# A change to a kernel

A Trainium2 kernel in raw Bass. Each change is traced through the code before it is run; then its result is given, and at the end why.

## The inputs

The reference program's inputs, by name, type and shape:

~~~text
x: float32 [16, 256, 256]
ctx_768: float32 [16, 120, 192]
mask_BxS_bf1: bool [16, 256]
mask_BxS2_bf1: bool [16, 120]
L0_xattn_Wq: float32 [256, 512]
L0_xattn_Wk: float32 [192, 512]
L0_xattn_Wv: float32 [192, 512]
L0_xattn_Wo: float32 [512, 256]
L0_xattn_bo: float32 [256]
L0_ffn_weight: float32 [256, 256]
L0_ffn_bias: float32 [256]
L1_xattn_w_q: float32 [256, 256]
L1_xattn_b_q: float32 [256]
L1_xattn_w_k: float32 [192, 256]
L1_xattn_b_k: float32 [256]
L1_xattn_w_v: float32 [192, 256]
L1_xattn_b_v: float32 [256]
L1_xattn_w_o: float32 [256, 256]
L1_xattn_b_o: float32 [256]
L1_ffn_gate_w: float32 [16, 256]
L1_ffn_expert_w: float32 [16, 256, 256]
L1_ffn_expert_b: float32 [16, 256]
L2_xattn_Wq: float32 [256, 1024]
L2_xattn_Wk: float32 [192, 1024]
L2_xattn_Wv: float32 [192, 1024]
L2_xattn_Wout: float32 [1024, 256]
L2_xattn_bout: float32 [256]
L2_ffn_ternary_weight: int32 [256, 256]
L2_ffn_bias: float32 [256]
L2_ffn_act_scale: float32 []
L3_xattn_Wq: float32 [256, 128]
L3_xattn_Wk: float32 [192, 128]
L3_xattn_Wv: float32 [192, 256]
L3_xattn_W_film_in: float32 [256, 512]
L3_xattn_b_film_in: float32 [512]
L3_xattn_W_film_out: float32 [256, 512]
L3_xattn_b_film_out: float32 [512]
L3_xattn_g_norm_in: float32 [256]
L3_xattn_b_norm_in: float32 [256]
L3_xattn_g_norm_out: float32 [256]
L3_xattn_b_norm_out: float32 [256]
L3_xattn_g_ffn: float32 [256]
L3_xattn_b_ffn: float32 [256]
L3_xattn_W1: float32 [256, 1024]
L3_xattn_b1: float32 [1024]
L3_xattn_W2: float32 [1024, 256]
L3_xattn_b2: float32 [256]
L3_xattn_log_dt: float32 [256]
L3_xattn_A_re: float32 [256, 64]
L3_xattn_A_im: float32 [256, 64]
L3_xattn_C_re: float32 [256, 64]
L3_xattn_C_im: float32 [256, 64]
L3_xattn_D_skip: float32 [256]
L3_xattn_mod_gate: float32 []
L3_ffn_Wr: float32 [8, 256]
L3_ffn_Wqkv: float32 [8, 256, 384]
L3_ffn_Wo: float32 [8, 128, 256]
~~~

## The kernel

This version passes the check below. Parts that the changes do not touch are left out, as marked.

~~~python
from contextlib import ExitStack
import numpy as np
import concourse.bass as bass
from concourse import mybir
F32 = mybir.dt.float32
BF16 = mybir.dt.bfloat16
F32R = mybir.dt.float32r
I32 = mybir.dt.int32
U32 = mybir.dt.uint32
U8 = mybir.dt.uint8
ALU = mybir.AluOpType
ACT = mybir.ActivationFunctionType
AX = mybir.AxisListType
P = 128
B, S, D = 16, 256, 256
NCTX, DC = 120, 192
LANES = S // P
TILES = B * LANES
DK = D // P
CP = DC // 2
# ... lines 21 to 24 left out
        self.sem, self.base = sem, 0
    def count(self, n):
        return self.base + n + 1
class Chain:
    def __init__(self, eng, sem):
        self.eng, self.sem, self.n = eng, sem, 0
    def restart(self):
        if self.n:
            self.eng.sem_clear(self.sem)
        self.n = 0
    def restart_always(self):
        self.eng.sem_clear(self.sem)
        self.n = 0
    def link(self, instruction):
        self.n += 1
        instruction.then_inc(self.sem, 1)
        self.eng.wait_ge(self.sem, self.n)
def program(nc, io, out, stages):
    with ExitStack() as ctx:
        whole = Whole(nc, io, ctx)
        load_x(nc, whole)
        held, held_for_one = ctx.enter_context(ExitStack()), ctx.enter_context(ExitStack())
        for lifetime, stage in stages:
# ... lines 48 to 59 left out
class Whole:
    def __init__(self, nc, io, ctx):
        self.nc, self.io = nc, io
        self.x_res = ctx.enter_context(nc.sbuf_tensor("x_res", [P, TILES + 1, D], F32))
        self.ident = ctx.enter_context(nc.sbuf_tensor("ident", [P, P], F32))
        self.ident16 = ctx.enter_context(nc.sbuf_tensor("ident16", [P, P], BF16))
        self.ones = ctx.enter_context(nc.sbuf_tensor("ones", [P, P], F32))
# ... lines 67 to 71 left out
        self.psum = ctx.enter_context(nc.psum_tensor("psum", [P, 8, 512], F32))
        self.counters = {}
        self.held = {}
        self.ctx = ctx
        self.chains = {e: ctx.enter_context(nc.semaphore(f"{e}_chain")) for e in ("dve", "pool", "act")}
    def counter(self, name):
        if name not in self.counters:
            self.counters[name] = Counter(self.ctx.enter_context(self.nc.semaphore(name)))
        return self.counters[name]
    def lane(self, s):
        return self.psum[:, 4 * s:4 * s + 4, :]
    def advance(self, **events):
        for name, n in events.items():
            self.counters[name].base += n
# ... lines 86 to 88 left out
def load_x(nc, w):
    loaded = w.counter("inputs_loaded")
    for name in LOOKED_BACK:
        w.counter(name).base = HEAD_START
    with nc.Block() as block:
        @block.sync
        def _(sp):
            for name in LOOKED_BACK:
                sp.sem_inc(w.counter(name).sem, HEAD_START)
            x_tiles = w.io["x"].rearrange("b (l p) d -> p (b l) d", p=P)
            step = TILES // 4
            for c in range(4):
                sp.dma_start(w.x_res[:, c * step:(c + 1) * step, :],
                             x_tiles[:, c * step:(c + 1) * step, :]).then_inc(loaded.sem, 16)
            sp.dma_start(w.ident[:, :], w.io["ident"]).then_inc(loaded.sem, 16)
            sp.wait_ge(loaded.sem, 16 * 5)
        @block.vector
        def _(dve):
            dve.memset(w.ones[:, :], 1.0)
            dve.memset(w.x_res[:, TILES, :], 0.0)
            dve.memset(w.neg_half[:, :], -0.5)
            dve.memset(w.eps[:, :], LN_EPS)
            dve.wait_ge(loaded.sem, 16 * 5)
            dve.tensor_copy(w.ident16[:, :], w.ident[:, :])
    loaded.base += 16 * 5
def store_x(nc, w, out):
    stored = w.counter("output_stored")
    with nc.Block() as block:
        @block.sync
        def _(sp):
            out_tiles = out.rearrange("b (l p) d -> p (b l) d", p=P)
            step = TILES // 4
            for c in range(4):
                sp.dma_start(out_tiles[:, c * step:(c + 1) * step, :],
                             w.x_res[:, c * step:(c + 1) * step, :]).then_inc(stored.sem, 16)
            sp.wait_ge(stored.sem, 16 * 4)
def layernorm_stats(dve, w, chain, u, s):
    chain.link(dve.bn_stats(w.stats[:, s, :], w.x_res[:, u, :]))
    dve.bn_aggr(w.mean_var[:, s, :], w.stats[:, s, :]).then_inc(w.counter("stats_ready").sem, 1)
def layernorm_rstd(pool, w, chain, u, s):
    pool.wait_ge(w.counter("stats_ready").sem, w.counter("stats_ready").count(u))
    chain.link(pool.tensor_tensor(w.rstd[:, s:s + 1], w.mean_var[:, s, 1:2], w.eps[:, 0:1], ALU.add))
    pool.tensor_tensor(w.rstd[:, s:s + 1], w.rstd[:, s:s + 1], w.neg_half[:, 0:1],
                       ALU.pow).then_inc(w.counter("rstd_ready").sem, 1)
def layernorm_apply(dve, w, xn, u, s):
    dve.wait_ge(w.counter("rstd_ready").sem, w.counter("rstd_ready").count(u))
    return dve.tensor_scalar(xn, w.x_res[:, u, :], w.mean_var[:, s, 0:1], w.rstd[:, s:s + 1],
                             ALU.subtract, ALU.mult)
def transpose_tile(pe, w, xn, bank, ident):
# ... lines 138 to 143 stand in the diff
    parts = inner // P
    per = P // pad
    scale = float(dim) ** -0.5
    def prefetch(nc, w, ctx):
        io = w.io
        def sb(name, shape, dt=F32):
            return ctx.enter_context(nc.sbuf_tensor(f"{tag}_{name}", shape, dt))
        wq = sb("wq", [P, DK, inner])
        wk = sb("wk", [CP, 2, inner])
        wv = sb("wv", [CP, 2, inner])
        wo = sb("wo", [P, parts, D])
        bo = sb("bo", [2, D])
        ctx_t = sb("ctx_t", [CP, 2, B, NCTX])
        bq = sb("bq", [P, parts])
        bk = sb("bk", [P, parts])
        bv = sb("bv", [2, inner])
        padded = pad != dim
        biased = q_b is not None
        cleared = w.counter("weights_cleared")
        loaded = w.counter(f"{tag}_weights_loaded")
        loads = []
        if padded:
            for k in range(DK):
                loads.append((wq[:, k, :].rearrange("p (h e) -> p h e", e=pad)[:, :, 0:dim],
                              io[q_w][k * P:(k + 1) * P, :].rearrange("p (h e) -> p h e", e=dim)))
            for k in range(2):
                for dst, src in ((wk, io[k_w]), (wv, io[v_w])):
                    loads.append((dst[:, k, :].rearrange("p (h e) -> p h e", e=pad)[:, :, 0:dim],
                                  src[k * CP:(k + 1) * CP, :].rearrange("p (h e) -> p h e", e=dim)))
            for r in range(per):
                loads.append((wo[r * pad:r * pad + dim, :, :],
                              io[o_w].rearrange("(k r e) n -> r e k n", r=per, e=dim)[r]))
        else:
            loads.append((wq[:, :, :], io[q_w].rearrange("(k p) n -> p k n", p=P)))
            loads.append((wk[:, :, :], io[k_w].rearrange("(k p) n -> p k n", p=CP)))
            loads.append((wv[:, :, :], io[v_w].rearrange("(k p) n -> p k n", p=CP)))
            loads.append((wo[:, :, :], io[o_w].rearrange("(k p) n -> p k n", p=P)))
# ... lines 181 to 190 left out
        with nc.allow_non_contiguous_dma(reason="padded weights"), nc.Block() as block:
            @block.sync
            def _(sp):
                if padded:
                    sp.wait_ge(cleared.sem, cleared.count(0))
                for dst, src in loads:
                    sp.dma_start(dst, src).then_inc(loaded.sem, 16)
            @block.gpsimd
            def _(pool):
                if padded:
                    for t in (wq, wk, wv, wo):
                        pool.memset(t[:, :, :], 0.0)
                    for t in (bq, bk):
                        pool.memset(t[:, :], 0.0)
                    pool.memset(bv[:, :], 0.0).then_inc(cleared.sem, 1)
        if padded:
            cleared.base += 1
        w.held[tag] = (wq, wk, wv, wo, bo, ctx_t, bq, bk, bv, 16 * len(loads))
    def stage(nc, w, ctx):
        def sb(name, shape, dt=F32):
            return ctx.enter_context(nc.sbuf_tensor(f"{tag}_{name}", shape, dt))
        wq, wk, wv, wo, bo, ctx_t, bq, bk, bv, all_loaded = w.held[tag]
        loaded = w.counter(f"{tag}_weights_loaded")
        biased = q_b is not None
        bo_high = sb("bo_high", [2, D], F32R)
        bo_parts = sb("bo_parts", [2, D], F32R)
        bv_high = sb("bv_high", [2, inner], F32R)
        bv_parts = sb("bv_parts", [2, inner], F32R)
        is_low = sb("is_low", [2, 1])
        ones_r = sb("ones_r", [2, P], F32R)
        ctx_b = sb("ctx_b", [CP, 2, NCTX])
        k_t = sb("k_t", [P, parts, NCTX])
        v = sb("v", [NCTX, inner])
        xn = sb("xn", [P, LANES, D])
        xn_t = sb("xn_t", [P, DK, P])
        q_t = sb("q_t", [P, parts, P])
        top = sb("top", [P, per, parts])
        total = sb("total", [P, per, parts])
        prob = sb("prob", [P, LANES, per, parts, NCTX])
        prob_t = sb("prob_t", [NCTX, per, parts, P])
        attn_t = sb("attn_t", [P, parts, P])
        sig = w.counter
        ctx_copied, k_psum, k_ready, v_psum, v_ready = (
            sig(n) for n in ("ctx_copied", "k_psum", "k_ready", "v_psum", "v_ready"))
        xn_ready, xn_t_psum, xn_t_ready = sig("xn_ready"), sig("xn_t_psum"), sig("xn_t_ready")
        q_psum, q_ready = sig("q_psum"), sig("q_ready")
        scores_psum, shifted, exped = sig("scores_psum"), sig("shifted"), sig("exped")
        normalised, rows_split = sig("normalised"), sig("rows_split")
        prob_t_psum, prob_t_ready = sig("prob_t_psum"), sig("prob_t_ready")
        attn_psum, attn_ready = sig("attn_psum"), sig("attn_ready")
        out_psum, x_updated = sig("out_psum"), sig("x_updated")
        scores = w.psum[:, 0:per, 0:parts * NCTX].rearrange("p r (k j) -> p r k j", j=NCTX)
        softmax_is_long = per > 2
        def turns(eng, turn):
            def some(t):
                return lambda ahead: 0 <= t + ahead < TILES
# ... lines 247 to 253 left out
        with nc.Block() as block:
            @block.gpsimd
            def _(pool):
                chain = Chain(pool, w.chains["pool"])
                pool.wait_ge(loaded.sem, all_loaded)
                def turn(t, s, batch, exists):
# ... lines 260 to 263 left out
                    if s == 0 and exists(2):
                        if exists(0):
                            pool.wait_ge(v_psum.sem, v_psum.count(batch))
                        pool.tensor_copy(ctx_b[:, :, :], ctx_t[:, :, batch + 1, :]).then_inc(ctx_copied.sem, 1)
# ... lines 268 to 270 left out
            def _(dve):
                chain = Chain(dve, w.chains["dve"])
                dve.wait_ge(loaded.sem, all_loaded)
# ... lines 274 to 279 left out
                dve.engine_nop().then_inc(rows_split.sem, 1)
                def keep_queries(u):
                    dve.wait_ge(q_psum.sem, q_psum.count(u))
# ... lines 283 to 289 left out
                def turn(t, s, batch, exists):
# ... lines 291 to 293 left out
                    all_keys = [P, per, parts, NCTX]
# ... lines 295 to 322 left out
            def _(act):
                act.wait_ge(loaded.sem, all_loaded)
                def turn(t, s, batch, exists):
# ... lines 326 to 339 left out
                    if exists(1):
                        act.wait_ge(shifted.sem, shifted.count(t + 1))
                        act.activation(prob[:, 1 - s, :, :, :], prob[:, 1 - s, :, :, :], ACT.Exp,
                                       scale=scale).then_inc(exped.sem, 1)
# ... lines 344 to 354 left out
            def _(pe):
                pe.wait_ge(loaded.sem, all_loaded)
                pe.wait_ge(rows_split.sem, rows_split.count(0))
                def turn(t, s, batch, exists):
                    if exists(1):
# ... lines 360 to 364 left out
                        for r in range(per):
                            for k in range(parts):
                                rows = slice(r * pad, (r + 1) * pad)
# ... lines 368 to 425 left out
        w.advance(rows_split=1, **{name: TILES for name in (
            "stats_ready", "rstd_ready", "xn_ready", "xn_t_psum", "xn_t_ready", "q_psum", "q_ready",
            "scores_psum", "shifted", "exped", "normalised", "attn_psum", "attn_ready", "out_psum",
            "x_updated")})
        w.advance(prob_t_psum=TILES * per, prob_t_ready=TILES * per)
    return prefetch, stage
def quantised_stage(tag, prepare):
    per_token = tag == "int8"
    def stage(nc, w, ctx):
        io = w.io
        def sb(name, shape, dt=F32):
            return ctx.enter_context(nc.sbuf_tensor(f"{tag}_{name}", shape, dt))
# ... lines 438 to 441 left out
        xn = sb("xn", [P, LANES, D])
# ... lines 443 to 448 left out
        sig = w.counter
        xn_ready, xn_t_psum, xn_t_ready = sig("xn_ready"), sig("xn_t_psum"), sig("xn_t_ready")
        out_psum, x_updated, x_biased = sig("out_psum"), sig("x_updated"), sig("x_biased")
        def turns(eng, turn):
            def some(t):
                return lambda ahead: 0 <= t + ahead < TILES
# ... lines 455 to 516 left out
            def _(act):
                def turn(t, s, exists):
                    if exists(1):
                        act.wait_ge(xn_t_psum.sem, xn_t_psum.count(t + 1))
                        act.activation(x_qt[:, 1 - s, :, :], w.lane(1 - s)[:, 0, 0:P].bitcast(BF16)
                                       .rearrange("p (k t) -> p k t", t=P), ACT.Copy).then_inc(xn_t_ready.sem, 1)
                turns(act, turn)
# ... lines 524 to 543 left out
    weight = sb("weight", [P, DK, D])
# ... lines 545 to 548 left out
    loaded, quantised, turned = w.counter("weights_loaded"), w.counter("w_quantised"), w.counter("w_turned")
    all_loaded = loaded.base + 32
    with nc.Block() as block:
        @block.sync
        def _(sp):
            sp.dma_start(weight[:, :, :], w.io["L0_ffn_weight"].rearrange("(m p) n -> p m n", p=P)
                         ).then_inc(loaded.sem, 16)
            sp.dma_start(bias[:, :], w.io["L0_ffn_bias"].partition_broadcast(P)).then_inc(loaded.sem, 16)
            sp.wait_ge(loaded.sem, all_loaded)
# ... lines 558 to 590 left out
    loaded.base = all_loaded
    w.advance(w_quantised=1, w_turned=1)
def prepare_ternary(nc, w, sb, w_t, w_scale, bias):
    weight = sb("weight", [P, DK, D], I32)
    loaded = w.counter("weights_loaded")
    all_loaded = loaded.base + 48
    with nc.Block() as block:
        @block.sync
        def _(sp):
            sp.dma_start(weight[:, :, :], w.io["ternary_t"].rearrange("(k p) n -> p k n", p=P)
                         ).then_inc(loaded.sem, 16)
            sp.dma_start(bias[:, :], w.io["L2_ffn_bias"].partition_broadcast(P)).then_inc(loaded.sem, 16)
            sp.dma_start(w_scale[:, 0:1], w.io["act_scale"].partition_broadcast(P)).then_inc(loaded.sem, 16)
            sp.wait_ge(loaded.sem, all_loaded)
        @block.vector
        def _(dve):
            chain = Chain(dve, w.chains["dve"])
            dve.wait_ge(loaded.sem, all_loaded)
            chain.link(dve.tensor_scalar(w_scale[:, 0:1], w_scale[:, 0:1], 1e-5, None, ALU.max))
            chain.link(dve.reciprocal(w_scale[:, 1:2], w_scale[:, 0:1]))
            chain.link(dve.tensor_scalar(w_t[:, :, :], weight[:, :, :], -1.0, None, ALU.add))
            chain.restart()
    loaded.base = all_loaded
EXPERTS = 16
PAIRS = EXPERTS // 2
CUTS = 4
EC = EXPERTS // CUTS
def place_experts(nc, w, ctx):
    w.held["experts"] = ctx.enter_context(nc.sbuf_tensor("moe_we", [P, DK, EXPERTS, D], F32))
# ... lines 620 to 623 left out
        def _(sp):
            for c in range(CUTS):
                for k in range(DK):
                    sp.dma_start(we[:, k, c * EC:(c + 1) * EC, :],
                                 w.io["expert_t"][k * P:(k + 1) * P, c * EC:(c + 1) * EC, :]
                                 ).then_inc(w.counter(f"cut{c}_loaded").sem, 16)
def experts_stage(nc, w, ctx):
    io = w.io
    def sb(name, shape, dt=F32):
        return ctx.enter_context(nc.sbuf_tensor(f"moe_{name}", shape, dt))
# ... lines 634 to 640 left out
    ones_r = sb("ones_r", [P, P], F32R)
    is_low = sb("is_low", [2, 1])
    iota = sb("iota", [P, EXPERTS])
    xn = sb("xn", [P, LANES, D])
    xn_t = sb("xn_t", [P, LANES, DK, P])
    xn_high = sb("xn_high", [P, LANES, DK, P], F32R)
    xn_low = sb("xn_low", [P, LANES, DK, P], F32R)
    top = sb("top", [P, LANES])
    e = sb("e", [P, LANES, EXPERTS])
    total = sb("total", [P, LANES])
# ... lines 651 to 654 left out
    weight = sb("weight", [P, LANES, EXPERTS])
    RING = 3
    gated = sb("gated", [P, RING, 2, D])
    sig = w.counter
    loaded = sig("weights_loaded")
# ... lines 660 to 663 left out
    xn_ready, xn_t_psum, xn_t_ready = sig("xn_ready"), sig("xn_t_psum"), sig("xn_t_ready")
    parts_ready = sig("xn_parts_ready")
    gate_psum, shifted, exped = sig("scores_psum"), sig("shifted"), sig("exped")
# ... lines 667 to 671 left out
        def _(sp):
            sp.dma_start(gate[:, :, :], io["gate_t"].rearrange("(k p) e -> p k e", p=P)).then_inc(loaded.sem, 16)
            sp.dma_start(iota[:, :], io["iota"][0:EXPERTS].partition_broadcast(P)).then_inc(loaded.sem, 16)
            for row in range(2):
                sp.dma_start(be[row:row + 1, :, :], io["L1_ffn_expert_b"].rearrange("(a e) n -> a e n", a=1)
                             ).then_inc(loaded.sem, 16)
# ... lines 678 to 831 left out
    loaded.base = few_loaded
# ... lines 833 to 835 left out
    w.advance(expert_psum=TILES * PAIRS, gated_ready=TILES * PAIRS, gated_used=TILES * PAIRS,
              we_high_ready=CUTS, we_low_ready=CUTS, expert_bias_ready=1, expert_bias_cleared=1)
def global_attention_stage(nc, w, ctx):
    heads, dim = 8, 128
    scale = 1.5 * float(dim) ** -0.5
    chunk = 4 * NCTX
    chunks = B // 4
    KEYS = B * NCTX
    KT = KEYS // P
    QT = 4
    QW = QT * P
# ... lines 847 to 851 left out
    io = w.io
    def sb(name, shape, dt=F32):
        return ctx.enter_context(nc.sbuf_tensor(f"global_{name}", shape, dt))
    ctx_t = sb("ctx_t", [CP, 2, KEYS])
    xn = sb("xn", [P, LANES, D])
    xn_t = sb("xn_t", [P, DK, TILES * P])
    bout = sb("bout", [P, D])
    wk = sb("wk", [CP, 2, dim])
    wv = sb("wv", [CP, 2, dim])
    wq = sb("wq", [P, DK, dim])
    wo = sb("wo", [P, D])
# ... lines 863 to 865 left out
    prob = sb("prob", [P, 2, QT, KEYS])
    part_sum = sb("part_sum", [P, 2, QT, chunks])
    inverse = sb("inverse", [P, 2, QT])
    top = sb("top", [P, chunks])
    bias = sb("bias", [P, 2])
    prob_t_high, prob_t_low = (sb(n, [P, RING, QW], F32R) for n in ("prob_t_high", "prob_t_low"))
    attn_t = sb("attn_t", [P, QW])
    sig = w.counter
    loaded, bout_loaded = sig("weights_loaded"), sig("bout_loaded")
    kv_loaded, wq_loaded, wo_loaded = sig("kv_weights_loaded"), sig("wq_loaded"), sig("wo_loaded")
    xn_ready, xn_t_psum, xn_t_ready = sig("xn_ready"), sig("xn_t_psum"), sig("xn_t_ready")
    k_psum, k_high_ready, k_ready = sig("k_psum"), sig("k_high_ready"), sig("k_ready")
    v_psum, v_high_ready, v_ready = sig("v_psum"), sig("v_high_ready"), sig("v_ready")
    q_psum, q_high_ready, q_ready = sig("q_psum"), sig("q_high_ready"), sig("q_ready")
    scores_psum, bias_ready, exped = sig("scores_psum"), sig("shifted"), sig("exped")
    prob_t_psum, high_ready, low_ready = sig("prob_t_psum"), sig("prob_t_high_ready"), sig("prob_t_low_ready")
    attn_psum, attn_ready = sig("attn_psum"), sig("attn_ready")
    out_psum, x_updated = sig("out_psum"), sig("x_updated")
    def over_tiles(eng, turn):
        def some(t):
            return lambda ahead: 0 <= t + ahead < TILES
# ... lines 887 to 895 left out
        def _(sp):
            sp.dma_start(bout[:, :], io["L2_xattn_bout"].partition_broadcast(P)).then_inc(bout_loaded.sem, 16)
            sp.dma_start(ctx_t[:, :, :], io["ctx_t"].rearrange("(k p) b j -> p k (b j)", p=CP)
                         ).then_inc(loaded.sem, 16)
# ... lines 900 to 903 left out
            def turn(t, s, exists):
                if s == 0:
                    chain.restart_always()
                if exists(2):
                    layernorm_rstd(pool, w, chain, t + 2, s)
                if exists(1):
                    pool.wait_ge(xn_ready.sem, xn_ready.count(t + 1))
                    pool.tensor_tensor(w.x_res[:, t + 1, :], w.x_res[:, t + 1, :], bout[:, :], ALU.add)
# ... lines 912 to 916 left out
            def turn(t, s, exists):
                if s == 0:
                    chain.restart_always()
                if exists(2):
                    layernorm_stats(dve, w, chain, t + 2, s)
                if exists(1):
                    if exists(-1):
                        dve.wait_ge(xn_t_psum.sem, xn_t_psum.count(t - 1))
                    layernorm_apply(dve, w, xn[:, 1 - s, :], t + 1, 1 - s).then_inc(xn_ready.sem, 1)
# ... lines 926 to 928 left out
        def _(act):
            def turn(t, s, exists):
                if exists(1):
                    act.wait_ge(xn_t_psum.sem, xn_t_psum.count(t + 1))
                    act.activation(xn_t[:, :, bass.ds((t + 1) * P, P)], w.lane(1 - s)[:, 0, 0:D]
                                   .rearrange("p (k t) -> p k t", t=P), ACT.Copy).then_inc(xn_t_ready.sem, 1)
            over_tiles(act, turn)
        @block.tensor
        def _(pe):
            def turn(t, s, exists):
                if exists(1):
                    if exists(-1):
                        pe.wait_ge(xn_t_ready.sem, xn_t_ready.count(t - 1))
                    pe.wait_ge(xn_ready.sem, xn_ready.count(t + 1))
                    transpose_tile(pe, w, xn[:, 1 - s, :], w.lane(1 - s)[:, 0, :],
                                   w.ident[:, :]).then_inc(xn_t_psum.sem, 1)
            over_tiles(pe, turn)
# ... lines 946 to 1149 left out
            def turn(n, par, k):
                for j in range(QT):
                    last = pe.transpose(w.psum[:, 4 + k % 2, j * P:(j + 1) * P],
                                        prob[:, par, j, k * P:(k + 1) * P], w.ident[:, :])
                last.then_inc(prob_t_psum.sem, 1)
# ... lines 1155 to 1245 left out
    w.advance(shifted=heads * TILES, scores_psum=heads * TILES * chunks, exped=heads * TILES * chunks)
    w.advance(**{name: heads * QUADS * KT for name in ("prob_t_psum", "prob_t_high_ready", "prob_t_low_ready")})
    w.advance(out_psum=heads * QUADS * 2, x_updated=heads * QUADS * 2)
N_STATE = 64
SEQ_A, SEQ_B = 16, 16
FREQ = 2 * S
# ... lines 1252 to 1255 left out
def spectral_kernel(nc, w, ctx):
    io = w.io
# ... lines 1258 to 1260 left out
    sig = w.counter
    loaded, gathered = sig("weights_loaded"), sig("lags_gathered")
# ... lines 1263 to 1265 left out
    with ExitStack() as once, nc.Block() as block:
        def sb(name, shape):
            return once.enter_context(nc.sbuf_tensor(f"ssm_{name}", shape, F32))
# ... lines 1269 to 1271 left out
        r, turn, tan, cos, sin, half = (sb(n, [P, D]) for n in ("r", "turn", "tan", "cos", "sin", "half"))
# ... lines 1273 to 1281 left out
        all_loaded = loaded.base + 16 * n_loads
# ... lines 1283 to 1406 left out
    loaded.base = all_loaded
    gathered.base += 16 * GROUP * B_PARTS
    w.advance(ssm_dve=5, ssm_act=10, states_made=1, lag_psum=1, lag_copied=B_PARTS, spectra_psum=1)
    return by_cos, by_sin, by_last
def selective_stage(nc, w, ctx):
    heads, dim, top_k = 4, 32, 32
# ... lines 1413 to 1415 left out
    scale = float(dim) ** -0.5
    io = w.io
    by_cos, by_sin, by_last = spectral_kernel(nc, w, ctx)
    def sb(name, shape, dt=F32):
        return ctx.enter_context(nc.sbuf_tensor(f"sel_{name}", shape, dt))
    wq = sb("wq", [P, DK, heads * dim])
    wk = sb("wk", [CP, 2, heads * dim])
    wv = sb("wv", [CP, 2, D])
# ... lines 1424 to 1427 left out
    is_low = sb("is_low", [2, 1])
    ones_r = sb("ones_r", [2, P], F32R)
    rows = {n: sb(n, [P, D]) for n in ("g_norm_in", "b_norm_in", "g_ffn", "b_ffn", "g_norm_out", "b_norm_out",
                                       "b2", "D_skip")}
# ... lines 1432 to 1441 left out
    ctx_t = sb("ctx_t", [CP, 2, B, NCTX])
    ctx_b = sb("ctx_b", [CP, 2, NCTX])
    k_t = sb("k_t", [P, NCTX])
    v = sb("v", [NCTX, D])
    xl_t = sb("xl_t", [P, DK, LANES, P])
    q_t = sb("q_t", [P, LANES, P])
    score = sb("score", [P, heads, LANES, NCTX])
    rest = sb("rest", [P, heads, LANES, NCTX])
    top = sb("top", [P, heads, LANES])
    best = sb("best", [P, heads, LANES, 8])
    total = sb("total", [P, heads, LANES])
# ... lines 1453 to 1469 left out
    sig = w.counter
    loaded = sig("weights_loaded")
# ... lines 1472 to 1490 left out
    all_loaded = loaded.base + 16 * len(loads)
# ... lines 1492 to 1518 left out
        _, mean_var, r = norms[half]
# ... lines 1520 to 1522 left out
    with nc.allow_non_contiguous_dma(reason="biases by partition"), nc.Block() as block:
        @block.sync
        def _(sp):
            for dst, src in loads:
                sp.dma_start(dst, src).then_inc(loaded.sem, 16)
            for dst, src in late_loads:
                sp.dma_start(dst, src).then_inc(late_loaded.sem, 16)
# ... lines 1530 to 1537 left out
                    pool.tensor_copy(ctx_b[:, :, :], ctx_t[:, :, i, :]).then_inc(c_["ctx_copied"].sem, 1)
# ... lines 1539 to 1626 left out
                        "p (l t) -> p l t", t=P)).then_inc(c_["q_ready"].sem, 1)
# ... lines 1628 to 1705 left out
                    dve.tensor_tensor(tiles, tiles, y[:, :, :], ALU.add).then_inc(c_["x_updated"].sem, 1)
# ... lines 1707 to 1722 left out
                    last.then_inc(c_["exped"].sem, 1)
# ... lines 1724 to 1778 left out
                    last.then_inc(c_["q_psum"].sem, 1)
# ... lines 1780 to 1858 left out
def chosen_attention_stage(nc, w, ctx):
# ... lines 1860 to 1862 left out
    GROUPS = 2
    io = w.io
    N = B * slots
    def sb(name, shape, dt=F32):
        return ctx.enter_context(nc.sbuf_tensor(f"cho_{name}", shape, dt))
# ... lines 1868 to 1884 left out
    xn_t = sb("xn_t", [P, LANES, DK, P])
# ... lines 1886 to 1897 left out
    all_loaded = loaded.base + 16 * len(loads)
    xn_ready, xn_t_psum, xn_t_ready = sig("xn_ready"), sig("xn_t_psum"), sig("xn_t_ready")
    gate_psum, exped = sig("scores_psum"), sig("exped")
# ... lines 1901 to 1903 left out
        def _(sp):
            sp.dma_start(wr[:, :, :], io["wr_t"].rearrange("(k p) e -> p k e", p=P)).then_inc(wr_loaded.sem, 16)
            for dst, src in loads:
                sp.dma_start(dst, src).then_inc(loaded.sem, 16)
# ... lines 1908 to 2008 left out
        def _(pool):
            def turn(i, par, has_next):
                pool.wait_ge(gather_psum.sem, gather_psum.count(i - 2))
                pool.tensor_copy(xn_b[:, par, :, :], xn_all[:, bass.ds(i * LANES, LANES), :]
                                 ).then_inc(xn_kept.sem, 1)
            over_pairs(pool, turn)
# ... lines 2015 to 2022 left out
            def turn(i, par, has_next):
                if has_next:
                    dve.wait_ge(gather_psum.sem, gather_psum.count(i - 1))
                    one_hot(i + 1, 1 - par)
                dve.wait_ge(gather_psum.sem, gather_psum.count(i))
                for k in range(DK):
                    dve.tensor_copy(gathered[:, k, :, i, :], w.psum[:, 4 * par + k, 0:D]
                                    .rearrange("p (e j) -> p e j", j=slots)).then_inc(gather_kept.sem, 1)
# ... lines 2031 to 2033 left out
        def _(act):
            def turn(i, par, has_next):
                act.wait_ge(gather_psum.sem, gather_psum.count(i))
                for c in range(2):
                    act.activation(rope[:, c, :, i, :], w.psum[:, 4 * par + 2 + c, 0:D]
                                   .rearrange("p (e j) -> p e j", j=slots), ACT.Copy).then_inc(rope_kept.sem, 1)
            over_pairs(act, turn)
# ... lines 2041 to 2056 left out
    with nc.Block() as block:
# ... lines 2058 to 2085 left out
        def _(dve):
            chain = Chain(dve, w.chains["dve"])
            chain.restart_always()
            for e in range(experts):
# ... lines 2090 to 2100 left out
                dve.engine_nop().then_inc(qkv_kept.sem, 1)
# ... lines 2102 to 2106 left out
    top = sb("top", [P, GROUPS])
    total = sb("total", [P, GROUPS])
# ... lines 2109 to 2112 left out
    q_staged, v_staged, scores_psum, shifted = (sig(n) for n in ("q_staged", "v_staged", "scores_psum", "shifted"))
    normalised, prob_t_psum, prob_t_ready = (sig(n) for n in ("normalised", "prob_t_psum", "prob_t_ready"))
    attn_psum, attn_ready, put_psum, put_ready = (sig(n) for n in ("attn_psum", "attn_ready", "put_psum",
                                                                  "put_ready"))
    hot_t_psum, hot_t_ready, out_psum, x_updated = (sig(n) for n in ("hot_t_psum", "hot_t_ready", "out_psum",
# ... lines 2118 to 2123 left out
    with nc.Block() as block:
        @block.gpsimd
        def _(pool):
            def turn(i, now, nxt):
                if nxt:
                    if now:
                        pool.wait_ge(scores_psum.sem, scores_psum.count(i))
                    pool.tensor_copy(q_b[:, :, :], gathered[:, 0, :, i + 1, :]).then_inc(q_staged.sem, 1)
                    if now:
                        pool.wait_ge(prob_t_psum.sem, prob_t_psum.count(i))
                    pool.tensor_copy(v_b[:, :, :], v_all[:, :, i + 1, :]).then_inc(v_staged.sem, 1)
            over_batches(pool, turn)
        @block.vector
        def _(dve):
            chain = Chain(dve, w.chains["dve"])
            def turn(i, now, nxt):
                chain.restart_always()
                if now:
                    dve.wait_ge(prob_t_psum.sem, prob_t_psum.count(i))
                    dve.tensor_copy(turned_all[:, :, :, :], w.psum[:, 1, :].rearrange(
                        "p (g c t) -> p g c t", g=GROUPS, t=P)).then_inc(prob_t_ready.sem, 1)
                if nxt:
                    in_group = [P, GROUPS, P]
                    dve.wait_ge(scores_psum.sem, scores_psum.count(i + 1))
# ... lines 2148 to 2150 left out
                    dve.tensor_tensor(masked[:, :, :], masked[:, :, :],
                                      top[:, :].unsqueeze(2).to_broadcast(in_group),
                                      ALU.subtract).then_inc(shifted.sem, 1)
# ... lines 2154 to 2162 left out
                    dve.wait_ge(exped.sem, exped.count(i + 1))
                    chain.link(dve.reciprocal(total[:, :], total[:, :]))
                    dve.tensor_tensor(masked[:, :, :], masked[:, :, :],
                                      total[:, :].unsqueeze(2).to_broadcast(in_group),
                                      ALU.mult).then_inc(normalised.sem, 1)
                if now:
                    dve.wait_ge(out_psum.sem, out_psum.count(i))
                    tiles = w.x_res[:, bass.ds(i * LANES, LANES), :]
                    dve.tensor_tensor(tiles, tiles, w.psum[:, 5, :].rearrange("p (l d) -> p l d", d=D),
                                      ALU.add).then_inc(x_updated.sem, 1)
# ... lines 2173 to 2175 left out
        def _(act):
            def turn(i, now, nxt):
                if now:
                    act.wait_ge(hot_t_psum.sem, hot_t_psum.count(i))
                    act.activation(hot_t[:, :, :], w.psum[:, 2, :].rearrange("p (g s) -> p g s", g=GROUPS),
                                   ACT.Copy).then_inc(hot_t_ready.sem, 1)
                    act.wait_ge(attn_psum.sem, attn_psum.count(i))
                    act.activation(attn[:, :, :], w.psum[:, 3, 0:GROUPS * P].rearrange("p (g t) -> p g t", t=P),
                                   ACT.Copy).then_inc(attn_ready.sem, 1)
                if nxt:
                    act.wait_ge(shifted.sem, shifted.count(i + 1))
# ... lines 2187 to 2189 left out
                    last.then_inc(exped.sem, 1)
                if now:
                    act.wait_ge(put_psum.sem, put_psum.count(i))
                    act.activation(put[:, :, :], w.psum[:, 4, :].rearrange("p (g d) -> p g d", d=D),
                                   ACT.Copy).then_inc(put_ready.sem, 1)
            over_batches(act, turn)
        @block.tensor
        def _(pe):
            def turn(i, now, nxt):
                groups = [(g, slice(g * HALF, (g + 1) * HALF)) for g in range(GROUPS)]
                if now:
                    pe.wait_ge(normalised.sem, normalised.count(i))
                    pe.wait_ge(v_staged.sem, v_staged.count(i))
                    for g, es in groups:
                        pe.transpose(w.psum[:, 1, 2 * g * P:(2 * g + 1) * P], masked[:, g, :], w.ident[:, :])
                        last = pe.transpose(w.psum[:, 1, (2 * g + 1) * P:(2 * g + 2) * P], v_b[:, es, :],
                                            w.ident[:, :])
                    last.then_inc(prob_t_psum.sem, 1)
                    pe.wait_ge(hot_ready.sem, hot_ready.count(i))
                    for g, es in groups:
                        for s in range(LANES):
                            at = (g * LANES + s) * P
                            last = pe.transpose(w.psum[:, 2, at:at + P], hot[:, s, es, :], w.ident[:, :])
                    last.then_inc(hot_t_psum.sem, 1)
                if nxt:
                    pe.wait_ge(q_staged.sem, q_staged.count(i + 1))
                    for g, es in groups:
                        last = pe.matmul(w.psum[:, 0, g * P:(g + 1) * P], q_b[:, es, :],
                                         gathered[:, 1, es, i + 1, :], start=True, stop=True)
                    last.then_inc(scores_psum.sem, 1)
                if now:
                    pe.wait_ge(prob_t_ready.sem, prob_t_ready.count(i))
                    for g, _ in groups:
                        last = pe.matmul(w.psum[:, 3, g * P:(g + 1) * P], turned_all[:, g, 1, :],
                                         turned_all[:, g, 0, :], start=True, stop=True)
                    last.then_inc(attn_psum.sem, 1)
                    pe.wait_ge(attn_ready.sem, attn_ready.count(i))
                    for g, _ in groups:
                        for x in range(HALF):
                            rows = slice(x * slots, (x + 1) * slots)
                            last = pe.matmul(w.psum[rows, 4, g * D:(g + 1) * D], attn[:, g, rows],
                                             wo[:, g * HALF + x, :], start=True, stop=True)
                    last.then_inc(put_psum.sem, 1)
                    pe.wait_ge(put_ready.sem, put_ready.count(i))
                    pe.wait_ge(hot_t_ready.sem, hot_t_ready.count(i))
                    pe.wait_ge(x_updated.sem, x_updated.count(i - 1))
                    for s in range(LANES):
                        for g, _ in groups:
                            last = pe.matmul(w.psum[:, 5, s * D:(s + 1) * D], hot_t[:, g, s * P:(s + 1) * P],
                                             put[:, g, :], start=(g == 0), stop=(g == GROUPS - 1))
                    last.then_inc(out_psum.sem, 1)
            over_batches(pe, turn)
    w.advance(**{name: B for name in (
# ... lines 2243 to 2250 stand in the diff
def first_stage(nc, w, ctx):
    load_self0(nc, w, ctx)
    self0(nc, w, ctx)
STAGES = [
    ("compute", first_stage),
    ("hold", place_experts),
    ("hold for one stage", load_self1),
    ("compute", quantised_stage("int8", prepare_int8)),
    ("hold", load_experts),
    ("last of one stage", self1),
    ("last of all", experts_stage),
    ("compute", global_attention_stage),
    ("compute", quantised_stage("ternary", prepare_ternary)),
    ("compute", selective_stage),
    ("compute", chosen_attention_stage),
]
def shape_tables():
    turn = 2.0 * np.pi / FREQ
    f = np.arange(S)
    t = np.arange(S)
    cos = np.cos(turn * np.outer(t, f))
    sin = np.sin(turn * np.outer(t, f))
    last = np.cos(np.pi * t)
    with_last = sin.copy()
    with_last[:, 0] = last
    weight = np.where(f == 0, 1.0, 2.0) / FREQ
# ... lines 2277 to 2335 left out
~~~

## The check

Each version is built for the chip and then run in the instruction-level simulator with its race detector on. The run must end, and the outputs must be finite and agree with the reference within bounds. A version can fail by a data race, a semaphore race, a deadlock, NaN or inf, wrong values, a read of memory that it has not written, or a refusal by the build. The simulator fills memory that was never written with NaN and refuses most reads of bytes that still belong to an earlier tile.

## Change 1, to the kernel above

~~~diff
--- before.py
+++ after.py
@@ -138,6 +138,248 @@
     for k in range(DK):
         last = pe.transpose(bank[:, k * P:(k + 1) * P], xn[:, k * P:(k + 1) * P], ident)
     return last
+def wide_heads_stage(tag, q_w, k_w, v_w, o_w, o_b):
+    heads, dim = 8, 64
+    inner = heads * dim
+    parts = inner // P
+    per = P // dim
+    scale = float(dim) ** -0.5
+    def prefetch(nc, w, ctx):
+        io = w.io
+        def sb(name, shape, dt=F32):
+            return ctx.enter_context(nc.sbuf_tensor(f"{tag}_{name}", shape, dt))
+        wq = sb("wq", [P, DK, inner])
+        wk = sb("wk", [CP, 2, inner])
+        wv = sb("wv", [CP, 2, inner])
+        wo = sb("wo", [P, parts, D])
+        bo = sb("bo", [2, D])
+        ctx_t = sb("ctx_t", [CP, 2, B, NCTX])
+        loaded = w.counter(f"{tag}_weights_loaded")
+        with nc.allow_non_contiguous_dma(reason="rows of a weight for each part"), nc.Block() as block:
+            @block.sync
+            def _(sp):
+                sp.dma_start(wq[:, :, :], io[q_w].rearrange("(k p) n -> p k n", p=P)).then_inc(loaded.sem, 16)
+                sp.dma_start(wk[:, :, :], io[k_w].rearrange("(k p) n -> p k n", p=CP)).then_inc(loaded.sem, 16)
+                sp.dma_start(wv[:, :, :], io[v_w].rearrange("(k p) n -> p k n", p=CP)).then_inc(loaded.sem, 16)
+                sp.dma_start(wo[:, :, :], io[o_w].rearrange("(k p) n -> p k n", p=P)).then_inc(loaded.sem, 16)
+                sp.dma_start(bo[:, :], io[o_b].partition_broadcast(2)).then_inc(loaded.sem, 16)
+                sp.dma_start(ctx_t[:, :, :, :],
+                             io["ctx_t"].rearrange("(k p) b j -> p k b j", p=CP)).then_inc(loaded.sem, 16)
+        w.held[tag] = (wq, wk, wv, wo, bo, ctx_t, 16 * 6)
+    def stage(nc, w, ctx):
+        def sb(name, shape, dt=F32):
+            return ctx.enter_context(nc.sbuf_tensor(f"{tag}_{name}", shape, dt))
+        wq, wk, wv, wo, bo, ctx_t, all_loaded = w.held[tag]
+        loaded = w.counter(f"{tag}_weights_loaded")
+        bo_high = sb("bo_high", [2, D], F32R)
+        bo_parts = sb("bo_parts", [P, D], F32R)
+        is_low = sb("is_low", [2, 1])
+        ones_r = sb("ones_r", [P, P], F32R)
+        ctx_b = sb("ctx_b", [CP, 2, NCTX])
+        k_t = sb("k_t", [P, parts, NCTX])
+        v = sb("v", [NCTX, inner])
+        xn = sb("xn", [P, LANES, D])
+        xn_t = sb("xn_t", [P, DK, P])
+        q_t = sb("q_t", [P, parts, P])
+        top = sb("top", [P, per, parts])
+        total = sb("total", [P, per, parts])
+        prob = sb("prob", [P, LANES, per, parts, NCTX])
+        prob_t = sb("prob_t", [NCTX, per, parts, P])
+        attn_t = sb("attn_t", [P, parts, P])
+        sig = w.counter
+        ctx_copied, k_psum, k_ready, v_psum, v_ready = (
+            sig(n) for n in ("ctx_copied", "k_psum", "k_ready", "v_psum", "v_ready"))
+        xn_ready, xn_t_psum, xn_t_ready = sig("xn_ready"), sig("xn_t_psum"), sig("xn_t_ready")
+        q_psum, q_ready = sig("q_psum"), sig("q_ready")
+        scores_psum, shifted, exped = sig("scores_psum"), sig("shifted"), sig("exped")
+        normalised, rows_split = sig("normalised"), sig("rows_split")
+        prob_t_psum, prob_t_ready = sig("prob_t_psum"), sig("prob_t_ready")
+        attn_psum, attn_ready = sig("attn_psum"), sig("attn_ready")
+        out_psum, x_updated = sig("out_psum"), sig("x_updated")
+        scores = w.psum[:, 0:per, 0:parts * NCTX].rearrange("p r (k j) -> p r k j", j=NCTX)
+        v_bank, k_bank, prob_t_banks, attn_bank = 2, 3, (4, 5), 4
+        small_bank, q_bank = 6, 7
+        def turns(eng, turn):
+            def some(t):
+                return lambda ahead: 0 <= t + ahead < TILES
+            for t in range(-3, 0):
+                turn(t, t % LANES, t // LANES, some(t))
+            with eng.Fori(0, B - 2) as i:
+                for s in range(LANES):
+                    turn(i * LANES + s, s, i, lambda ahead: True)
+            for t in range(TILES - 4, TILES):
+                turn(t, t % LANES, t // LANES, some(t))
+        with nc.Block() as block:
+            @block.gpsimd
+            def _(pool):
+                chain = Chain(pool, w.chains["pool"])
+                pool.wait_ge(loaded.sem, all_loaded)
+                def turn(t, s, batch, exists):
+                    if s == 0:
+                        chain.restart_always()
+                    if exists(3):
+                        layernorm_rstd(pool, w, chain, t + 3, 1 - s)
+                    if s == 0 and exists(2):
+                        if exists(0):
+                            pool.wait_ge(v_psum.sem, v_psum.count(batch))
+                        pool.tensor_copy(ctx_b[:, :, :], ctx_t[:, :, batch + 1, :]).then_inc(ctx_copied.sem, 1)
+                turns(pool, turn)
+                chain.restart_always()
+            @block.vector
+            def _(dve):
+                chain = Chain(dve, w.chains["dve"])
+                dve.wait_ge(loaded.sem, all_loaded)
+                dve.tensor_scalar(is_low[:, :], w.ident[0:2, 1:2], -1.0, None, ALU.mult)
+                dve.memset(bo_parts[:, :].bitcast(F32), 0.0)
+                chain.link(dve.tensor_copy(ones_r[:, :], w.ones[:, :]))
+                chain.link(dve.tensor_copy(bo_high[:, :], bo[:, :]))
+                chain.link(dve.scalar_tensor_tensor(bo_parts[0:2, :], bo_high[:, :].bitcast(F32), is_low[:, :],
+                                                    bo[:, :], ALU.mult, ALU.add))
+                dve.engine_nop().then_inc(rows_split.sem, 1)
+                def turn(t, s, batch, exists):
+                    if s == 0:
+                        chain.restart_always()
+                    p = 1 - s
+                    all_keys = [P, per, parts, NCTX]
+                    if exists(1):
+                        dve.wait_ge(scores_psum.sem, scores_psum.count(t + 1))
+                        chain.link(dve.tensor_reduce(top[:, :, :], scores, AX.X, ALU.max))
+                        dve.tensor_tensor(prob[:, p, :, :, :], scores,
+                                          top[:, :, :].unsqueeze(3).to_broadcast(all_keys),
+                                          ALU.subtract).then_inc(shifted.sem, 1)
+                    if exists(3):
+                        layernorm_stats(dve, w, chain, t + 3, p)
+                    if exists(1):
+                        dve.wait_ge(exped.sem, exped.count(t + 1))
+                        chain.link(dve.tensor_reduce(total[:, :, :], prob[:, p, :, :, :], AX.X, ALU.add))
+                        chain.link(dve.reciprocal(total[:, :, :], total[:, :, :]))
+                        dve.tensor_tensor(prob[:, p, :, :, :], prob[:, p, :, :, :],
+                                          total[:, :, :].unsqueeze(3).to_broadcast(all_keys),
+                                          ALU.mult).then_inc(normalised.sem, 1)
+                    if exists(3):
+                        layernorm_apply(dve, w, xn[:, p, :], t + 3, p).then_inc(xn_ready.sem, 1)
+                    if exists(0):
+                        dve.wait_ge(out_psum.sem, out_psum.count(t))
+                        dve.tensor_tensor(w.x_res[:, t, :], w.psum[:, small_bank, D:2 * D], w.x_res[:, t, :],
+                                          ALU.add).then_inc(x_updated.sem, 1)
+                turns(dve, turn)
+                chain.restart_always()
+            @block.scalar
+            def _(act):
+                act.wait_ge(loaded.sem, all_loaded)
+                def turn(t, s, batch, exists):
+                    if exists(0):
+                        for r in range(per):
+                            act.wait_ge(prob_t_psum.sem, prob_t_psum.count(t * per + r))
+                            act.activation(prob_t[:, r, :, :], w.psum[0:NCTX, prob_t_banks[r], 0:parts * P]
+                                           .rearrange("p (k t) -> p k t", t=P),
+                                           ACT.Copy).then_inc(prob_t_ready.sem, 1)
+                    if exists(2):
+                        act.wait_ge(xn_t_psum.sem, xn_t_psum.count(t + 2))
+                        act.activation(xn_t[:, :, :],
+                                       w.psum[:, small_bank, 0:D].rearrange("p (k t) -> p k t", t=P),
+                                       ACT.Copy).then_inc(xn_t_ready.sem, 1)
+                    if exists(1):
+                        act.wait_ge(shifted.sem, shifted.count(t + 1))
+                        act.activation(prob[:, 1 - s, :, :, :], prob[:, 1 - s, :, :, :], ACT.Exp,
+                                       scale=scale).then_inc(exped.sem, 1)
+                    if exists(0):
+                        act.wait_ge(attn_psum.sem, attn_psum.count(t))
+                        act.activation(attn_t[:, :, :],
+                                       w.psum[:, attn_bank, 0:parts * P].rearrange("p (k t) -> p k t", t=P),
+                                       ACT.Copy).then_inc(attn_ready.sem, 1)
+                    if exists(2):
+                        act.wait_ge(q_psum.sem, q_psum.count(t + 2))
+                        act.activation(q_t[:, :, :],
+                                       w.psum[:, q_bank, 0:parts * P].rearrange("p (k t) -> p k t", t=P),
+                                       ACT.Copy).then_inc(q_ready.sem, 1)
+                    if s == 0 and exists(2):
+                        act.wait_ge(k_psum.sem, k_psum.count(batch + 1))
+                        act.activation(k_t[:, :, :], w.psum[:, k_bank, 0:parts * NCTX]
+                                       .rearrange("p (k j) -> p k j", j=NCTX),
+                                       ACT.Copy).then_inc(k_ready.sem, 1)
+                    if s == 1 and exists(1):
+                        act.wait_ge(v_psum.sem, v_psum.count(batch + 1))
+                        act.activation(v[:, :], w.psum[0:NCTX, v_bank, 0:inner], ACT.Copy).then_inc(v_ready.sem, 1)
+                turns(act, turn)
+            @block.tensor
+            def _(pe):
+                pe.wait_ge(loaded.sem, all_loaded)
+                pe.wait_ge(rows_split.sem, rows_split.count(0))
+                def turn(t, s, batch, exists):
+                    if exists(1):
+                        if s == 1:
+                            pe.wait_ge(k_ready.sem, k_ready.count(batch + 1))
+                        pe.wait_ge(q_ready.sem, q_ready.count(t + 1))
+                        if exists(0):
+                            pe.wait_ge(shifted.sem, shifted.count(t))
+                        for k in range(parts):
+                            for r in range(per):
+                                rows = slice(r * dim, (r + 1) * dim)
+                                last = pe.matmul(w.psum[:, r, k * NCTX:(k + 1) * NCTX],
+                                                 q_t[rows, k, :], k_t[rows, k, :], start=True, stop=True)
+                        last.then_inc(scores_psum.sem, 1)
+                    if exists(0):
+                        pe.wait_ge(normalised.sem, normalised.count(t))
+                        for r in range(per):
+                            for k in range(parts):
+                                last = pe.transpose(w.psum[0:NCTX, prob_t_banks[r], k * P:(k + 1) * P],
+                                                    prob[:, s, r, k, :], w.ident[:, :])
+                            last.then_inc(prob_t_psum.sem, 1)
+                    if exists(2):
+                        pe.wait_ge(xn_ready.sem, xn_ready.count(t + 2))
+                        transpose_tile(pe, w, xn[:, s, :], w.psum[:, small_bank, :],
+                                       w.ident[:, :]).then_inc(xn_t_psum.sem, 1)
+                    if s == 0 and exists(2):
+                        pe.wait_ge(ctx_copied.sem, ctx_copied.count(batch + 1))
+                        for m in range(parts):
+                            for k in range(2):
+                                last = pe.matmul(w.psum[:, k_bank, m * NCTX:(m + 1) * NCTX],
+                                                 wk[:, k, m * P:(m + 1) * P], ctx_b[:, k, :],
+                                                 start=(k == 0), stop=(k == 1))
+                        last.then_inc(k_psum.sem, 1)
+                    if s == 1 and exists(1):
+                        for k in range(2):
+                            last = pe.matmul(w.psum[0:NCTX, v_bank, 0:inner], ctx_b[:, k, :], wv[:, k, :],
+                                             start=(k == 0), stop=(k == 1))
+                        last.then_inc(v_psum.sem, 1)
+                    if exists(0):
+                        if s == 0:
+                            pe.wait_ge(v_ready.sem, v_ready.count(batch))
+                        pe.wait_ge(prob_t_ready.sem, prob_t_ready.count(t * per + per - 1))
+                        for k in range(parts):
+                            for r in range(per):
+                                h = k * per + r
+                                last = pe.matmul(w.psum[r * dim:(r + 1) * dim, attn_bank, k * P:(k + 1) * P],
+                                                 v[:, h * dim:(h + 1) * dim], prob_t[:, r, k, :],
+                                                 start=True, stop=True)
+                        last.then_inc(attn_psum.sem, 1)
+                    if exists(2):
+                        pe.wait_ge(xn_t_ready.sem, xn_t_ready.count(t + 2))
+                        for m in range(parts):
+                            for k in range(DK):
+                                last = pe.matmul(w.psum[:, q_bank, m * P:(m + 1) * P],
+                                                 wq[:, k, m * P:(m + 1) * P], xn_t[:, k, :],
+                                                 start=(k == 0), stop=(k == DK - 1))
+                        last.then_inc(q_psum.sem, 1)
+                    if exists(0):
+                        pe.wait_ge(attn_ready.sem, attn_ready.count(t))
+                        if exists(-1):
+                            pe.wait_ge(x_updated.sem, x_updated.count(t - 1))
+                        out_bank = w.psum[:, small_bank, D:2 * D]
+                        pe.matmul(out_bank, ones_r[:, :], bo_parts[:, :], start=True, stop=False)
+                        for k in range(parts):
+                            last = pe.matmul(out_bank, attn_t[:, k, :], wo[:, k, :],
+                                             start=False, stop=(k == parts - 1))
+                        last.then_inc(out_psum.sem, 1)
+                turns(pe, turn)
+        w.advance(**{name: B for name in ("ctx_copied", "k_psum", "k_ready", "v_psum", "v_ready")})
+        w.advance(rows_split=1, **{name: TILES for name in (
+            "stats_ready", "rstd_ready", "xn_ready", "xn_t_psum", "xn_t_ready", "q_psum", "q_ready",
+            "scores_psum", "shifted", "exped", "normalised", "attn_psum", "attn_ready", "out_psum",
+            "x_updated")})
+        w.advance(prob_t_psum=TILES * per, prob_t_ready=TILES * per)
+    return prefetch, stage
 def attention_stage(tag, heads, dim, q_w, k_w, v_w, o_w, o_b, q_b=None, k_b=None, v_b=None):
     pad = max(dim, 32)
     inner = heads * pad
@@ -2243,8 +2485,8 @@
         "q_staged", "v_staged", "scores_psum", "shifted", "exped", "normalised", "prob_t_psum", "prob_t_ready",
         "attn_psum", "attn_ready", "put_psum", "put_ready", "hot_ready", "hot_t_psum", "hot_t_ready", "out_psum",
         "x_updated")})
-load_self0, self0 = attention_stage("self0", 8, 64, "L0_xattn_Wq", "L0_xattn_Wk", "L0_xattn_Wv", "L0_xattn_Wo",
-                                    "L0_xattn_bo")
+load_self0, self0 = wide_heads_stage("self0", "L0_xattn_Wq", "L0_xattn_Wk", "L0_xattn_Wv", "L0_xattn_Wo",
+                                     "L0_xattn_bo")
 load_self1, self1 = attention_stage("self1", 16, 16, "L1_xattn_w_q", "L1_xattn_w_k", "L1_xattn_w_v",
                                     "L1_xattn_w_o", "L1_xattn_b_o", "L1_xattn_b_q", "L1_xattn_b_k",
                                     "L1_xattn_b_v")
~~~

### Trace

1. Hunks in order.
   - Hunk 1 adds `wide_heads_stage`. Its `prefetch` issues six loads on `{tag}_weights_loaded`. Its `stage` has scores in banks 0-1, v in 2, k in 3, prob_t in 4-5, attn in 4, xn_t and out in bank 6 (columns 0:256 and 256:512), and q in 7. Turns run t=-3..-1, a Fori over i=0..13, then t=28..31.
   - Hunk 2 builds `load_self0, self0` from it, with tag "self0".

2. Loads. The six DMAs each add 16, and `all_loaded` is `16 * 6` = 96. Every engine that reads weights waits for 96 first. The wo view "(k p) n" puts head h=2k+r at partition r*64 of part k, matching `h = k * per + r`. No tensor outgrows its counterpart: `bo_parts` and `ones_r` gain partitions, not bytes per partition, and the bias tensors are absent. Space does not grow.

3. Prelude. `is_low` = -ident[0:2,1] gives 0 and -1. `bo_parts` is zeroed on 128 rows, then rows 0 and 1 become bo and bo-bo_high. Could the 128-row matmul read unwritten rows? `dve.memset(bo_parts[:, :].bitcast(F32), 0.0)` writes them, and `ones_r` is copied whole. Three links separate the memset and `is_low` from the nop that increments `rows_split`; PE waits for it.

4. First trips. Python gives t=-3: s=1, batch -2; t=-2: s=0, batch -1; t=-1: s=1, batch -1. At -3, stats, rstd and apply of tile 0 run in slot 0. At -2, tile 1 follows; Pool copies `ctx_t[..., 0, :]`; PE transposes tile 0, then makes k(0) and q(0). At -1, PE waits for k_ready(0) and q_ready(0), writes scores(0), then v(0). At t=0, v_ready(0) was supplied by ACT at t=-1. Everything needed by the first real turn exists.

5. Is there a cycle at even t? Pool's ctx copy follows rstd(t+3), which needs stats(t+3), which DVE issues after `shifted`(t+1), which needs scores(t+1). PE issues those scores before waiting for ctx_copied(batch+1). ACT's exp needs that same `shifted`; `attn_psum` needs prob_t_ready, issued earlier in ACT's turn. PE's final waits need attn_ready(t) and x_updated(t-1); the latter depends on out_psum(t-1). The order has no cycle.

6. Last trips. The Fori ends at t=27, with t+3=30 in range. At t=28, ctx index 15 is copied, k(15) is made and stats reach tile 31; t=29 makes v(15); t=31 only finishes. K copies happen at t=-2,0,...,28: 16 = B. Per-tile events number 32, and prob_t events 64 = `TILES * per`. The advances agree. In the Fori, x_updated.count(-1) is just its base.

7. SBUF reuse. Could ACT overwrite v while attn(t) at odd t reads it, since PE makes v_psum first? ACT's v copy comes after `act.wait_ge(attn_psum.sem, attn_psum.count(t))` in that turn, so no. k_t is rewritten after k_psum(batch+1), behind PE's scores(t+1). ctx_b is rewritten after v_psum(batch). q_t(t+2) waits for q_psum(t+2), after scores(t+1). xn_t(t+2) waits for its transpose, after q(t+1). xn slot p for t+3 is written after scores_psum(t+1), which implies that xn(t+1) was transposed. prob slot p has the same guard. prob_t and attn_t are rewritten only after later PE work.

8. LayerNorm slots: stats(t+3) reuses the slot of t+1, whose rstd_ready DVE already consumed at t-2. Pool rewrites rstd only after stats_ready(t+3), behind apply(t+1) on DVE's FIFO. Chain clears at s=0 come after every link has been waited on; the Fori body starts with a clear, so n is consistent on each iteration.

9. PSUM reuse, banks 0-5 and 7.
   - Scores(t+1) wait for `shifted`(t), after DVE's reads of banks 0-1.
   - k bank: k_ready(batch) was awaited at the preceding odd turn. v bank: v_ready(batch) was awaited at the preceding even turn.
   - Bank 4 holds both prob_t part 0 and attn. Could attn overwrite an unread transpose? PE waits for prob_t_ready(2t+1), after both ACT copies. The next transpose follows attn_ready(t). Closed both ways.
   - Bank 7: q(t+2) follows q_ready(t+1).

10. Bank 6. Transpose(t+2) follows the xn_t_ready(t+1) wait of turn t-1. The out group at 256:512 waits for x_updated(t-1) and xn_t_ready(t+2). Is the transpose of turn t ordered with DVE's read of out(t-1)? DVE emits xn_ready(t+2) before `dve.wait_ge(out_psum.sem, out_psum.count(t))` of turn t-1, and none of k_ready, q_ready(t+1), shifted(t), normalised(t) implies x_updated(t-1). So PE's write of columns 0:256 and ACT's copy of them have no semaphore order against DVE's read of 256:512. The bytes are disjoint, but the Trainium skill's PSUM page says that two engines on one bank and quadrant at once collide even at disjoint columns.

11. Can they meet in time? DVE reads just after normalised(t) and apply(t+2), once out_psum(t-1) is in. PE, after out_psum(t-1), has eight fp32 score matmuls of 120 columns and then, after normalised(t), eight fp32 transposes before touching bank 6. If DVE is late, only apply and one 256-column add stand against eight transposes; if PE is late, all sixteen instructions stand against that add. The add is likely over first. No overlapping access is expected, though no wait guarantees it.

12. Written bits. Every k, q and v group finishes before the next start in its bank. The transposes in bank 6 come before out's `start=True`, whose group is not interrupted; clearing bits there leaves transposed data intact. Attn halves use 64 partitions each, whole quadrants. Scores row tiles r=0 and r=1 go to separate banks.

13. Operand legality. GpSimd touches only SBUF. Stationary and moving operands share start partitions 0 or 64. The add reads one PSUM input. Score rows are 480 columns, and parts*P and inner are 512, within a bank.

14. Weighing: the event counts, values and byte-level orders are consistent. The riskiest access is the bank-6 transpose beside DVE's out read; disjoint columns and the eight intervening prob transposes keep it apart in practice, while `pe.wait_ge(x_updated.sem, x_updated.count(t - 1))` closes the same-byte hazard. A detector demanding logical order per bank would report a data race. A pass is the more likely forecast.

Verdict before the run: it passes the check (chance of passing: 77 in 100).

### Result

The version failed with a data race.

~~~text
PsumBankConflict: PSUM bank conflict (core 0): PE WRITE(psum) and the earlier DVE READ(psum) both use PSUM bank 6, partitions 0-31, and nothing orders them: the earlier instruction is DVE instruction #34 and engine PE is only synchronized with DVE instructions through #33.
Prior Instruction I-251 : DVE TensorTensor out=[dt.float32@x_res_set:R[DVE_tmp_256][[8448, 128], [1, 256]]] in=[dt.float32@psum_set+3328:[[4096, 128], [1, 256]], dt.float32@x_res_set:R[DVE_tmp_256][[8448, 128], [1, 256]]] op=AluOpType.add  update:S[x_updated]++1
Current Instruction I-613 :  PE Matmult wait:S[xn_ready]>=R[PE_tmp_584] out=[dt.float32@psum_set+3072:[[4096, 128], [1, 128]]] in=[dt.float32@ident_set:[[128, 128], [1, 128]], dt.float32@self0_xn_set+256:[[512, 128], [1, 128]]] start_tensor_calc=True stop_tensor_calc=True is_transpose=True tile_size=(128, 128) tile_position=(0, 0) 
~~~

## Trying a fix

Step 10 found this fault. DVE #34 is the add reading out(t-1) at psum+3328, bank 6 columns 256:512; I-613 is the PE transpose at psum+3072, columns 0:128. Its wait, `xn_ready`, reaches only #33, `layernorm_apply`. The transpose needs `x_updated.count(t - 1)` first.

~~~diff
--- before.py
+++ after.py
@@ -328,4 +328,6 @@
                             last.then_inc(prob_t_psum.sem, 1)
                     if exists(2):
+                        if exists(-1):
+                            pe.wait_ge(x_updated.sem, x_updated.count(t - 1))
                         pe.wait_ge(xn_ready.sem, xn_ready.count(t + 2))
                         transpose_tile(pe, w, xn[:, s, :], w.psum[:, small_bank, :],
~~~

The added wait puts DVE's read of out(t-1) before the transpose, and so before ACT's copy of bank 6. It adds no cycle: x_updated(t-1) needs out_psum(t-1), normalised(t) and apply(t+2), all fed by work ahead of the wait. The later wait on the same count stays for the last two turns. No count or space changes. The other banks recount as ordered; a fault further on in the run is the remaining risk. Chance of passing: 90 in 100.

The patched version passed the check.

The run confirms that the added `x_updated` wait orders the pair that the message named; the patched version was not run on a chip. This cures the fault. It gives up the overlap of PE's bank-6 transposes with DVE's add, and the later wait is now redundant wherever `exists(2)` holds. The same wait could also stand just before the prob transposes, at the cost of more overlap.

## Why change 1 failed

The bank decides, not the bytes. The Trainium skill's PSUM page requires two engines to be ordered per bank and quadrant, and the check applies this to `small_bank` although its two users hold disjoint columns. The printed lines do not show what protected `self0` before the change: it came from `attention_stage`, whose bank accesses are mostly left out.

By the skill, a chip does not arbitrate. Accesses that overlap raise `PSUM_COLLISION` and can return wrong data to DVE. Whether they would overlap in time is not run.

The trace in hindsight. Step 10 found the exact pair and the missing order. Step 11 went wrong by setting it aside: "No overlapping access is expected, though no wait guarantees it". It let relative durations count as protection. The check includes a race detector, which asks for an order whatever the timing. The eight score matmuls and eight prob transposes carry no wait for the add, so they prove nothing about it.

Step 14 repeated the error, calling the accesses kept apart "in practice" and a pass more likely, with the detector's rule named just before that forecast.

Step 10's second pair, ACT's copy of bank 6 beside DVE's read of it, was also unordered. In the patched version the same wait orders it, because ACT's copy waits for `xn_t_psum`(t+2), which PE raises after the wait. The counts in steps 2 and 6 hold.

To carry over. When two buffers are packed into one PSUM bank, require a semaphore chain between every cross-engine pair on that bank and quadrant, even for disjoint columns. An estimate that one access finishes first is not an order.
